# A change to a kernel

A Trainium2 kernel in raw Bass. Each change is traced through the code before it is run; then its result is given, and at the end why.

## The inputs

From the reference program:

~~~python
kernel_name = 'mk_adaln_attn_ffn_d1_seqx_r4_bd2cd5'
~~~

The reference program's inputs, by name, type and shape:

~~~text
x: float32 [16, 256, 256]
itok_B_0_8: int32 [16]
itok_B_0_15: int32 [16]
L0_cond_W1: float32 [10, 256, 64]
L0_cond_b1: float32 [10, 64]
L0_cond_W2: float32 [10, 64, 256]
L0_cond_b2: float32 [10, 256]
L0_cond_gamma: float32 [10, 256]
L0_cond_beta: float32 [10, 256]
L0_attn_segment_pos: int32 [2, 512]
L0_attn_Wq: float32 [256, 256]
L0_attn_Wk: float32 [16, 256]
L0_attn_Wv: float32 [16, 256]
L0_attn_Wf: float32 [256, 256]
L0_attn_bf: float32 [256]
L0_cond2_fc1_w: float32 [1024, 256]
L0_cond2_fc1_b: float32 [1024]
L0_cond2_fc2_w: float32 [192, 1024]
L0_cond2_fc2_b: float32 [192]
L0_cond2_experts_w: float32 [16, 64, 1024]
L0_cond2_experts_b: float32 [16, 64]
L0_ffn_w1_w: float32 [1024, 256]
L0_ffn_w1_s: float32 [1024]
L0_ffn_w2_w: float32 [1024, 256]
L0_ffn_w2_s: float32 [1024]
L0_ffn_h1_w: float32 [1024, 1024]
L0_ffn_h1_s: float32 [1024]
L0_ffn_h2_w: float32 [1024, 1024]
L0_ffn_h2_s: float32 [1024]
L0_ffn_w3_w: float32 [256, 1024]
L0_ffn_w3_s: float32 [256]
~~~

## The kernel

This version passes the check below. Parts that the changes do not touch are left out, as marked.

~~~python
from contextlib import ExitStack
import numpy as np
import concourse.bass as bass
from concourse import mybir
F32 = mybir.dt.float32
F32R = mybir.dt.float32r
BF16 = mybir.dt.bfloat16
I32 = mybir.dt.int32
U16 = mybir.dt.uint16
ALU = mybir.AluOpType
ACT = mybir.ActivationFunctionType
AX = mybir.AxisListType
P = 128
B, T, D = 16, 256, 256
KD = D // P
NT = T // P
TOK = B * T
L, A = 10, 64
NH, HD = 16, 16
NP = NH // 2
SLOT = 64
MAX_ROW = 3 * HD
HID = 1024
KH = HID // P
E, PART = 16, 64
SHARED = D - PART
EPS = 1e-5
QSCALE = HD ** -0.5
HEAD = 1
HEAD_STARTED = "xa_split expert_split y_ready yc_split out_ready unit_mm act_ready y_stored x1_stored x1_out out_stored c12_ready low_step".split()
TW = 512
TILES = TOK // TW
BT = TW // T
# ... lines 34 to 36 left out
FFN_COLS = W3_AT + KH * D
HALF = HID // 2
KB = HALF // P
PAIRS = TOK // (2 * TW)
CHUNKS = 2 * KB
A11, A12, A22, S1, S2, S3, S4, A21 = range(8)
STORED = 7
FACTORS = (A11, A12, S2, S3, A22, S1, S4)
PRODUCTS = len(FACTORS)
P1, P2, P6, P7, P4, P5, P3 = range(PRODUCTS)
OPERANDS = 2 * PRODUCTS + 4
OP_RING = 3
W_LOADS = 2 * 2 * PRODUCTS
W_RING = 7
W_PIECES = 6
CHECKED = CHUNKS + W_PIECES
HOMES = (dict(b11=0, b12=1, b21=2, b22=3, t1=0, t2=4, t3=1, t4=2, c11=5, c21=4, c22=1, c12=2),
         dict(b11=5, b12=2, b21=4, b22=1, t1=5, t2=0, t3=2, t4=4, c11=3, c21=0, c22=2, c12=4))
def operand_home(o):
    if o < 2 * PRODUCTS:
        return HOMES[o // PRODUCTS][("b11", "b21", "t2", "t3", "t4", "t1", "b22")[o % PRODUCTS]]
    return HOMES[1][("c11", "c21", "c22", "c12")[o - 2 * PRODUCTS]]
LATE = (2, 5)
FILLS = 6
UNITS = 2 * FILLS
PIECE = FFN_COLS // W_PIECES
def max_unit(u):
    return (0, 2 * u, 2) if u < 4 else (1, u - 4, 1)
def score_fill(f):
    if f in LATE:
        return 4 * LATE.index(f), 4, P, P
    return 2 * [0, 1, None, 2, 3][f], 2, 0, 0
def build(nc, x_t, x_tok, lang, expert, cond_w1, cond_w2, cond_vec, w_qv, w_k, w_f, b_f, ident_d, mask_d, key_row_d,
          fc1_w, fc1_b, fc2_w, fc2_b, exp_w, exp_b, ffn_d, hid_d, ffn_s, out_t):
    ctx = ExitStack()
    with ctx:
        def sb(name, shape, dt=F32, where=ctx):
            return where.enter_context(nc.sbuf_tensor(name, shape, dt))
        def sem(name):
            return ctx.enter_context(nc.semaphore(name))
        banks = [ctx.enter_context(nc.psum_tensor(f"bank{i}", [P, 512], F32)) for i in range(8)]
        ring, side, max_bank, score_bank = banks[0:2], banks[2:4], banks[4:6], banks[6:8]
        ffn_scratch = nc.dram_tensor("ffn_scratch", (P, FFN_COLS), F32).ap()
        hid_scratch = nc.dram_tensor("hid_scratch", (2, STORED, P, KB, HALF), F32).ap()
        x1_scratch = nc.dram_tensor("x1_scratch", (P, KD, TOK), F32).ap()
        y_scratch = nc.dram_tensor("y_scratch", (P, KD, TOK), F32).ap()
# ... lines 83 to 91 left out
        xa = yc = sb("tile_in", [P, KD, TW])
# ... lines 93 to 183 left out
        op_hi = sb("op_hi", [P, OP_RING, KB, TW], F32R, three)
        op_lo = sb("op_lo", [P, OP_RING, KB, TW], F32R, three)
# ... lines 186 to 191 left out
        block = ctx.enter_context(nc.Block())
        def is_first(n):
            return isinstance(n, int) and n == 0
        def all_iterations(eng, iteration):
            iteration(-1, 1, True, True, False, False)
            iteration(0, 0, True, True, True, False)
            with eng.Fori(0, (B - 4) // 2) as pair:
                for step in (1, 2):
                    iteration(2 * pair + step, step % 2, True, True, True, True)
            iteration(B - 3, 1, True, True, True, True)
            iteration(B - 2, 0, False, True, True, True)
            iteration(B - 1, 1, False, False, True, True)
        def settle(eng, name):
            eng.sem_inc(s[name], 1)
        @block.sync
        def _(sp):
            def load_front(n):
                l = sp.value_load(lang[0:1, bass.ds(n, 1)], min_val=0, max_val=L - 1)
                if not is_first(n):
                    sp.wait_ge(s["adapted_mm"], n)
                sp.dma_start(xt[:, :, :], x_t[:, :, bass.ds(n * T, T)]).then_inc(s["front_loaded"], 16)
                if is_first(n):
                    sp.wait_ge(s["row_made"], 2)
                sp.dma_start(w1c[:, :, 0:A], cond_w1[bass.ds(l, 1)].rearrange("a p k h -> p (a k) h")).then_inc(s["front_loaded"], 16)
                sp.dma_start(w2c[:, :], cond_w2[bass.ds(l, 1)].rearrange("a p h -> p (a h)")).then_inc(s["front_loaded"], 16)
                if not is_first(n):
                    sp.wait_ge(s["u_out"], n)
                    sp.wait_ge(s["norm_t_out"], n)
                    settle(sp, "sp_settled")
                sp.dma_start(xtok[:, :, :], x_tok[bass.ds(n, 1)].rearrange("a p t d -> p (a t) d")).then_inc(s["front_loaded"], 16)
                sp.dma_start(vec[:, :], cond_vec[bass.ds(l, 1)].rearrange("a p c -> p (a c)")).then_inc(s["front_loaded"], 16)
            def load_resid(b):
                if not is_first(b):
                    sp.wait_ge(s["x1_out"], HEAD + KD * b)
                sp.dma_start(resid[:, :, :], x_t[:, :, bass.ds(b * T, T)]).then_inc(s["resid_loaded"], 16)
            def move_maxima(n, odd):
                sp.wait_ge(s["max_t_out"], n + 1)
                settle(sp, "sp_settled")
                for par in range(2):
                    for part in range(2):
                        row, at = SLOT * par + MAX_ROW + part, (2 * par + part) * NP
                        sp.dma_start(q_t[odd][row:row + 1, :, :].bitcast(F32), m_t[at:at + NP, :].bitcast(F32)).then_inc(s["maxima_moved"], 16)
            def store_x1(b):
                sp.wait_ge(s["x1_out"], HEAD + KD * (b + 1))
                sp.dma_start(x1_scratch[:, :, bass.ds(b * T, T)], x1[:, :, :]).then_inc(s["x1_stored"], 16)
            def store_ffn():
                sp.dma_start(ffn_scratch[:, :], ffn_d).then_inc(s["ffn_copied"], 16)
            def load_ffn():
                sp.wait_ge(s["ffn_copied"], 16)
                sp.dma_start(ffn_w[:, :].bitcast(F32), ffn_scratch[:, :]).then_inc(s["ffn_loaded"], 16)
            load_front(0)
            sp.dma_start(ident[:, :], ident_d).then_inc(s["const_loaded"], 16)
            sp.dma_start(wqv[:, :, :], w_qv).then_inc(s["const_loaded"], 16)
            sp.dma_start(wk[:, :, :], w_k).then_inc(s["const_loaded"], 16)
            sp.dma_start(wf[:, :, :], w_f).then_inc(s["const_loaded"], 16)
            sp.dma_start(bf[:, :], b_f).then_inc(s["const_loaded"], 16)
            sp.dma_start(mask[:, :, :], mask_d).then_inc(s["const_loaded"], 16)
            sp.dma_start(key_row[:, :], key_row_d).then_inc(s["const_loaded"], 16)
            load_resid(0)
            sp.dma_start(fc1_raw[:, :], fc1_w[:, 0]).then_inc(s["raw_loaded"], 16)
            sp.dma_start(fc1_bias[:, :], fc1_b).then_inc(s["raw_loaded"], 16)
            sp.dma_start(scales[:, :], ffn_s).then_inc(s["raw_loaded"], 16)
            load_front(1)
            load_front(2)
            for c in range(2):
                sp.dma_start(comb[c][:, A11:A11 + 3, :], hid_d[c, :, 0:3, :]).then_inc(comb_loaded[c % 2], 16)
                sp.dma_start(comb[c][:, A21, :], hid_d[c, :, 3, :]).then_inc(comb_loaded[c % 2], 16)
            move_maxima(0, 0)
            load_front(3)
            move_maxima(1, 1)
            store_ffn()
            with sp.Fori(0, (B - 4) // 2) as pair:
                for step in (1, 2):
                    b = 2 * pair + step
                    load_front(b + 3)
                    store_x1(b - 1)
                    load_resid(b)
                    move_maxima(b + 1, 1 - step % 2)
            sp.wait_ge(s["x1_stored"], HEAD + 16 * BT)
            sp.dma_start(xa[:, :, :], x1_scratch[:, :, 0:TW]).then_inc(s["xa_loaded"], 16)
            for b in range(B - 3, B + 1):
                if b == B - 3:
                    load_ffn()
                store_x1(b - 1)
                if b < B:
                    load_resid(b)
                if b < B - 1:
                    move_maxima(b + 1, (b + 1) % 2)
                if b == B - 2:
                    sp.wait_ge(s["fc1_split"], 1)
                    sp.dma_start(fc1_raw[:, :], fc1_w[:, 1]).then_inc(s["raw_loaded"], 16)
            sp.wait_ge(s["x1_stored"], HEAD + 16 * B)
            sp.wait_ge(s["phase1_over"], 4)
            sp.dma_start(fc2_raw[:, :, :], fc2_w).then_inc(s["fc2_loaded"], 16)
            def load_expert(t):
                for j in range(BT):
                    e = sp.value_load(expert[0:1, bass.ds(t * BT + j, 1)], min_val=0, max_val=E - 1)
                    sp.dma_start(exp_raw[:, j], exp_w[bass.ds(e, 1)].rearrange("a p k h -> p (a k) h")).then_inc(s["expert_loaded"], 16)
                    sp.dma_start(fc2_bias[SHARED - P:P, 1 + j:2 + j], exp_b[bass.ds(e, 1)].rearrange("a p o -> p (a o)")).then_inc(s["bias_loaded"], 16)
            sp.dma_start(fc2_bias[:, 0:1], fc2_b[0]).then_inc(s["bias_loaded"], 16)
            for j in range(BT):
                sp.dma_start(fc2_bias[0:SHARED - P, 1 + j:2 + j], fc2_b[1, 0:SHARED - P]).then_inc(s["bias_loaded"], 16)
            def load_x(t):
                sp.wait_ge(s["xa_split"], HEAD + t)
                sp.dma_start(xa[:, :, :], x1_scratch[:, :, bass.ds(t * TW, TW)]).then_inc(s["xa_loaded"], 16)
            def cond2_tile(t, more):
                if not is_first(t):
                    sp.wait_ge(s["expert_split"], HEAD + BT * t)
                    sp.wait_ge(s["y_ready"], HEAD + (1 + BT) * t)
                    settle(sp, "sp_settled")
                load_expert(t)
                if more:
                    load_x(t + 1)
                else:
                    sp.wait_ge(s["xa_split"], HEAD + TILES)
                    sp.wait_ge(s["y_stored"], HEAD + 16)
                    sp.dma_start(yc[:, :, :], y_scratch[:, :, 0:TW]).then_inc(s["yc_loaded"], 16)
                sp.wait_ge(s["y_ready"], HEAD + (1 + BT) * (t + 1))
                sp.dma_start(y_scratch[:, :, bass.ds(t * TW, TW)], y[:, :, :]).then_inc(s["y_stored"], 16)
            with sp.Fori(0, TILES - 1) as t:
                cond2_tile(t, True)
            def load_y(t):
                sp.wait_ge(s["yc_split"], HEAD + t)
                sp.dma_start(yc[:, :, :], y_scratch[:, :, t * TW:(t + 1) * TW]).then_inc(s["yc_loaded"], 16)
            def load_w(pair, j):
                if j >= W_RING:
                    sp.wait_ge(s["h_mm"], KB * (2 * PRODUCTS * pair + (j - W_RING) // 2 + 1))
                elif pair:
                    sp.wait_ge(s["h_mm"], KB * (2 * PRODUCTS * (pair - 1) + (j + W_LOADS - W_RING) // 2 + 1))
                layer, i = divmod(j // 2, PRODUCTS)
                k = KB // 2 * (j % 2)
                sp.dma_start(w_ring[:, j % W_RING].bitcast(F32), hid_scratch[layer, FACTORS[i], :, k:k + KB // 2, :]).then_inc(w_loaded[j % W_RING], 16)
            def load_resid2(pair):
                if pair:
                    sp.wait_ge(s["out_ready"], HEAD + 2 * KD * pair)
                for half in range(2):
                    at = (2 * pair + half) * TW
                    sp.dma_start(resid2[:, half], x1_scratch[:, :, at:at + TW]).then_inc(s["resid2_loaded"], 16)
            sp.wait_ge(s["comb_stored"], 16 * CHUNKS)
            sp.wait_ge(s["comb_checked"], CHUNKS)
            sp.wait_ge(s["low_step"], HEAD + W_PIECES)
            for j in range(W_RING):
                load_w(0, j)
            cond2_tile(TILES - 1, False)
            load_y(1)
            sp.wait_ge(s["y_stored"], HEAD + 16 * TILES)
            sp.wait_ge(s["phase2_over"], 4)
            for pair in range(PAIRS):
                load_resid2(pair)
                for j in range(W_RING, W_LOADS):
                    load_w(pair, j)
                    if pair < PAIRS - 1 and j in (W_RING + 3, W_LOADS - 5):
                        load_y(2 * pair + (2 if j == W_RING + 3 else 3))
                if pair < PAIRS - 1:
                    for j in range(W_RING):
                        load_w(pair + 1, j)
                for half in range(2):
                    at = (2 * pair + half) * TW
                    sp.wait_ge(s["out_ready"], HEAD + KD * (2 * pair + half + 1))
                    sp.dma_start(out_t[:, :, at:at + TW], outs[:, :, :]).then_inc(s["out_stored"], 16)
            sp.wait_ge(s["out_stored"], HEAD + 16 * TILES)
        @block.gpsimd
        def _(pool):
            for name in HEAD_STARTED:
                pool.sem_inc(s[name], HEAD)
            nc.gpsimd.memset(q_parts[:, :, :, :], 0.0).then_inc(s["const_made"], 1)
            nc.gpsimd.memset(half[:, :], -0.5).then_inc(s["const_made"], 1)
            nc.gpsimd.memset(values_new[:, :, :], 0.0).then_inc(s["const_made"], 1)
            pool.wait_ge(s["const_made"], 3)
            nc.gpsimd.memset(values_new[:, :, HD:HD + 1], 1.0).then_inc(s["const_made"], 1)
            nc.gpsimd.memset(ones[:, :], 1.0).then_inc(s["const_made"], 1)
            pool.wait_ge(s["const_loaded"], 112)
            nc.gpsimd.tensor_copy(ident_b[:, :], ident[:, :]).then_inc(s["ident_made"], 1)
            def rstd_of(n):
                pool.wait_ge(s["veps_ready"], n + 1)
                if isinstance(n, int) and n == 0:
                    pool.wait_ge(s["const_made"], 5)
                nc.gpsimd.tensor_tensor(rstd[:, :], veps[:, :], half[:, :], ALU.pow).then_inc(s["rstd_ready"], 1)
            def high_again(n, t):
                pool.wait_ge(s["q_hi"], NT * n + t + 1)
                settle(pool, "pool_settled")
                nc.gpsimd.tensor_copy(q_parts[:, t, :, 2 * HD:3 * HD], q_parts[:, t, :, 0:HD]).then_inc(s["q_again"], 1)
            def move_keys(n, odd, late):
                pool.wait_ge(s["keys_low"], n + 1)
                pool.wait_ge(s["keys_out"], n + 1)
                if late:
                    pool.wait_ge(s["score_mm"], UNITS * (n - 1))
                settle(pool, "pool_settled")
                for par in range(2):
                    nc.gpsimd.tensor_scalar(keys[odd][:, par, :], keys_new[:, :].bitcast(F32), key_row[:, 1 + par:2 + par], None,
                                            ALU.mult).then_inc(s["keys_moved"], 1)
            def move_values(n, odd, late):
                pool.wait_ge(s["qv_out"], NT * (n + 1))
                if late:
                    pool.wait_ge(s["late_mm"], n - 1)
                settle(pool, "pool_settled")
                nc.gpsimd.tensor_copy(values[odd][:, :, :], values_new[:, :, :]).then_inc(s["values_moved"], 1)
            def causal(b, f):
                pool.wait_ge(s["exp_done"], UNITS * b + 2 * f + 2)
                settle(pool, "pool_settled")
                first = score_fill(f)[0]
                v = p1[:, first // 4] if f in LATE else p0[:, first // 2]
                v = v.rearrange("p a c t -> p (a c) t")[:, :, 0:P]
                nc.gpsimd.affine_select(out=v, in_=v, compare_op=ALU.is_ge, fill=0.0, base=0,
                                        pattern=[[0, v.shape[1]], [1, P]], channel_multiplier=-1).then_inc(s["masked"], 1)
# ... lines 397 to 416 left out
            rstd_of(0)
            move_keys(0, 0, False)
            high_again(0, 0)
            high_again(0, 1)
            def combine(c):
                pool.wait_ge(comb_loaded[c % 2], 32 * (c // 2 + 1))
                w = comb[c % 2]
                made = [(S1, A21, A22, ALU.add), (S2, S1, A11, ALU.subtract), (S3, A11, A21, ALU.subtract), (S4, A12, S2, ALU.subtract)]
                for i, (out, in0, in1, op) in enumerate(made):
                    if i:
                        pool.wait_ge(s["comb_made"], 4 * c + i)
                    nc.gpsimd.tensor_tensor(w[:, out, :], w[:, in0, :], w[:, in1, :], op).then_inc(s["comb_made"], 1)
# ... lines 429 to 433 left out
            pool.wait_ge(s["x1_stored"], HEAD + 16 * B)
            def cond2_tile(t, more):
                pool.wait_ge(s["expert_loaded"], 16 * BT * (t + 1))
                if t:
                    pool.wait_ge(s["unit_mm"], HEAD + (KH + KD) * t)
                settle(pool, "pool_settled")
                for j in range(BT):
                    nc.gpsimd.tensor_copy(fc2b_hi[:, :, j, SHARED - P:P], exp_raw[:, j]).then_inc(s["expert_hi"], 1)
                pool.wait_ge(s["expert_hi"], BT * (t + 1))
                for j in range(BT):
                    nc.gpsimd.tensor_tensor(fc2b_lo[:, :, j, SHARED - P:P], exp_raw[:, j], fc2b_hi[:, :, j, SHARED - P:P].bitcast(F32), ALU.subtract).then_inc(s["expert_split"], 1)
                if more:
                    combine(t + 1)
            for t in range(TILES):
                cond2_tile(t, t < TILES - 1)
            pool.wait_ge(s["expert_split"], HEAD + BT * TILES)
            pool.sem_inc(s["phase2_over"], 1)
        @block.scalar
        def _(act):
            def hidden(n):
                act.wait_ge(s["hidden_mm"], n + 1)
                nc.scalar.activation(h_t[0:A, :], side[0][0:A, 0:T], ACT.Relu, bias=vec[0:A, 4:5]).then_inc(s["hidden_out"], 1)
            def affine(n):
                act.wait_ge(s["norm_t_mm"], n + 1)
                for k in range(KD):
                    last = nc.scalar.activation(norm_t[:, k, :], side[0][:, k * T:(k + 1) * T], ACT.Identity,
                                                bias=vec[:, 2 + k:3 + k], scale=vec[:, k:k + 1])
                last.then_inc(s["norm_t_out"], 1)
            def queries_out(n, odd, t, j):
                act.wait_ge(s["q_t_mm"], 4 * n + 2 * t + j + 1)
                nc.scalar.activation(q_t[odd][:, 4 * j:4 * (j + 1), t * P:(t + 1) * P], ring[j][:, :].rearrange("p (c t) -> p c t", c=4),
                                     ACT.Copy).then_inc(s["q_t_out"], 1)
            def exponential(b, u):
                act.wait_ge(s["score_mm"], UNITS * b + u + 1)
                f, par = u // 2, u % 2
                first = score_fill(f)[0]
                dst = p1[:, first // 4, par] if f in LATE else p0[:, first // 2, par]
                nc.scalar.activation(dst.rearrange("p c t -> p (c t)"), score_bank[par][:, :], ACT.Exp).then_inc(s["exp_done"], 1)
            def products_out(b, late):
                act.wait_ge(s["late_mm" if late else "early_mm"], b + 1)
                g = 2 if late else 0
                nc.scalar.activation(pv[:, g:g + 2, :], ring[0 if late else 1][:, :].rearrange("p (g t) -> p g t", g=2),
                                     ACT.Copy).then_inc(s["late_out" if late else "early_out"], 1)
            def attention_out(b):
                act.wait_ge(s["att_t_mm"], b + 1)
                nc.scalar.activation(att_t[:, :, :], side[1][:, :].rearrange("p (k t) -> p k t", k=KD), ACT.Copy).then_inc(s["att_t_out"], 1)
            def maxima_out(n):
                act.wait_ge(s["max_t_mm"], n + 1)
                if not is_first(n):
                    act.wait_ge(s["maxima_moved"], 64 * n)
                nc.scalar.activation(m_t[:, :], max_bank[1][0:4 * NP, 0:T], ACT.Copy).then_inc(s["max_t_out"], 1)
# ... lines 485 to 518 left out
            def low_halves(w):
                return w.bitcast(U16).rearrange("p (n h) -> p n h", h=2)[:, :, 0]
            def load_chunk(c):
                act.wait_ge(s["comb_stored"], 16 * (c - 1))
                act.wait_ge(s["comb_checked"], c - 1)
                act.dma_start(comb[c % 2][:, A11:A11 + 3, :], hid_d[c, :, 0:3, :]).then_inc(comb_loaded[c % 2], 16)
                act.dma_start(comb[c % 2][:, A21, :], hid_d[c, :, 3, :]).then_inc(comb_loaded[c % 2], 16)
            def finish_chunk(c):
                act.wait_ge(s["comb_made"], 4 * (c + 1))
                layer, k = divmod(c, KB)
                if c:
                    act.wait_ge(s["comb_stored"], 16 * c)
                act.dma_start(hid_scratch[layer, :, :, k, :].rearrange("s p c -> p s c"), comb[c % 2][:, 0:STORED, :]).then_inc(s["comb_stored"], 16)
                if c:
                    act.wait_ge(s["comb_checked"], c)
                if c > 1:
                    act.wait_ge(s["low_step"], HEAD + c - 1)
                nc.scalar.activation(junk[:, :], low_halves(comb[c % 2][:, 0:STORED, :].rearrange("p s c -> p (s c)")), ACT.Copy,
                                     accum_out=low_sums[:, c:c + 1]).then_inc(s["comb_checked"], 1)
            def check_piece(t):
                act.wait_ge(s["comb_checked"], t + 2)
                nc.scalar.activation(junk[:, 0:PIECE], low_halves(ffn_w[:, t * PIECE:(t + 1) * PIECE]), ACT.Copy,
                                     accum_out=low_sums[:, t + CHUNKS:t + CHUNKS + 1]).then_inc(s["low_step"], 1)
# ... lines 542 to 545 left out
            act.wait_ge(s["ffn_loaded"], 16)
            def cond2_tile(t):
                for m in range(KH):
                    if m == 3 and t + 2 < CHUNKS:
                        load_chunk(t + 2)
                    act.wait_ge(s["unit_mm"], HEAD + (KH + KD) * t + m + 1)
                    if m >= 2:
                        act.wait_ge(s["act_ready"], HEAD + KH * t + m - 1)
                    else:
                        act.wait_ge(s["act_ready"], HEAD + KH * t)
                    nc.scalar.activation(g_raw[:, m % 2, :], banks[m % 6][:, :], ACT.Gelu, bias=fc1_bias[:, m:m + 1]).then_inc(s["raw_ready"], 1)
            for t in range(TILES):
# ... lines 558 to 560 left out
                if t < W_PIECES:
                    check_piece(t)
            act.wait_ge(s["raw_ready"], KH * TILES)
            act.sem_inc(s["phase2_over"], 1)
            act.wait_ge(s["phase2_over"], 4)
# ... lines 566 to 600 left out
            def y_high(t):
                act.wait_ge(s["yc_loaded"], 16 * (t + 1))
                act.wait_ge(s["in_mm"], 2 * KH * (t - 1))
                nc.scalar.activation(yc_hi[:, t % 2], yc[:, :, :], ACT.Copy).then_inc(s["yc_hi"], 1)
            def silu(pair, half, m):
                n = 2 * KH * pair + KH * half + m
                act.wait_ge(s["in_mm"], 2 * n + 1)
                if n >= 2:
                    act.wait_ge(s["prod_ready"], n - 1)
                nc.scalar.activation(sil[:, m % 2, :], banks[(2 * m) % 8][:, :], ACT.Silu, scale=SC_W1[:, m:m + 1]).then_inc(s["sil_ready"], 1)
# ... lines 611 to 613 left out
                def first_product(m):
                    act.wait_ge(s["h_mm"], KB * (PRODUCTS * run + P1) + m + 1)
                    act.wait_ge(s["c12_ready"], HEAD + KB * run)
                    nc.scalar.activation(u2[:, m, :], banks[m][:, :], ACT.Copy).then_inc(s["p1_out"], 1)
                def gelu(block, row, m, src, made):
                    nc.scalar.activation(x_blk[:, at[block], m], src, ACT.Gelu, scale=sc[:, KB * row + m:KB * row + m + 1]).then_inc(s[made], 1)
# ... lines 620 to 668 left out
        def _(dve):
            def add_adapted(n):
                dve.wait_ge(s["adapted_mm"], n + 1)
                nc.vector.tensor_tensor(u[:, :, :], side[1][:, :].rearrange("p (t d) -> p t d", t=NT), xtok[:, :, :], ALU.add).then_inc(s["u_out"], 1)
                dve.wait_ge(s["u_out"], n + 1)
                for t in range(NT):
                    nc.vector.bn_stats(stats[:, t, :], u[:, t, :]).then_inc(s["stats_ready"], 1)
                dve.wait_ge(s["stats_ready"], NT * (n + 1))
                settle(dve, "dve_settled")
                for t in range(NT):
                    nc.vector.bn_aggr(moments[:, t, :], stats[:, t, :]).then_inc(s["moments_ready"], 1)
                dve.wait_ge(s["moments_ready"], NT * (n + 1))
                nc.vector.tensor_scalar(veps[:, :], moments[:, :, 1], EPS, None, ALU.add).then_inc(s["veps_ready"], 1)
            def normalise(n):
                dve.wait_ge(s["rstd_ready"], n + 1)
                for t in range(NT):
                    nc.vector.tensor_scalar(norm[:, t, :], u[:, t, :], moments[:, t, 0:1], rstd[:, t:t + 1],
                                            ALU.subtract, ALU.mult).then_inc(s["norm_ready"], 1)
            def keys_of(n):
                dve.wait_ge(s["keys_mm"], n + 1)
                if not is_first(n):
                    dve.wait_ge(s["keys_moved"], 2 * n)
                src = side[0]
                nc.vector.tensor_scalar(keys_new[:, :], src[:, 0:T], key_row[:, 0:1], None, ALU.add).then_inc(s["keys_hi"], 1)
                dve.wait_ge(s["keys_hi"], n + 1)
                nc.vector.tensor_tensor(keys_new[32:64, :], src[32:64, 0:T], keys_new[32:64, :].bitcast(F32), ALU.subtract).then_inc(s["keys_low"], 1)
                nc.vector.tensor_tensor(keys_new[96:128, :], src[96:128, 0:T], keys_new[96:128, :].bitcast(F32), ALU.subtract).then_inc(s["keys_out"], 1)
            def queries_of(n, t):
                dve.wait_ge(s["qv_mm"], NT * n + t + 1)
                if not is_first(n):
                    dve.wait_ge(s["values_moved"], n)
                src = max_bank[0] if t else side[1]
                q = src[:, 0:D].rearrange("p (h c) -> p h c", h=NH)
                nc.vector.tensor_scalar(q_parts[:, t, :, 0:HD].bitcast(F32R), q, QSCALE, None, ALU.mult).then_inc(s["q_hi"], 1)
                dve.wait_ge(s["q_hi"], NT * n + t + 1)
                nc.vector.scalar_tensor_tensor(out=q_parts[:, t, :, HD:2 * HD].bitcast(F32R), in0=q, scalar=QSCALE, in1=q_parts[:, t, :, 0:HD],
                                               op0=ALU.mult, op1=ALU.subtract).then_inc(s["q_low"], 1)
                nc.vector.tensor_copy(values_new[:, t, 0:HD], src[:, D:D + HD]).then_inc(s["qv_out"], 1)
            def maximum(n, u):
                dve.wait_ge(s["max_mm"], UNITS * n + u + 1)
                t, first, pairs = max_unit(u)
                nc.vector.tensor_reduce(neg_max[:, t, first:first + pairs, :].rearrange("p c a -> p (c a)"),
                                        max_bank[u % 2][:, :].rearrange("p (c k) -> p c k", c=2 * pairs),
                                        AX.X, ALU.max, negate=True).then_inc(s["max_out"], 1)
            def split_fc1(k):
                dve.wait_ge(s["raw_loaded"], 48 + 16 * k)
                nc.vector.tensor_copy(fc1_hi[:, k, :], fc1_raw[:, :]).then_inc(s["fc1_hi_made"], 1)
                dve.wait_ge(s["fc1_hi_made"], k + 1)
                nc.vector.tensor_tensor(fc1_lo[:, k, :], fc1_raw[:, :], fc1_hi[:, k, :].bitcast(F32), ALU.subtract).then_inc(s["fc1_split"], 1)
            def split_maxima(b):
                dve.wait_ge(s["max_out"], UNITS * (b + 1))
                nm = neg_max[:, :, :, :].rearrange("p t c a -> p t a c")
                nc.vector.tensor_copy(m2[:, :, :, 0, :].bitcast(F32R), nm).then_inc(s["m2_hi"], 1)
                dve.wait_ge(s["m2_hi"], b + 1)
                nc.vector.tensor_tensor(m2[:, :, :, 1, :].bitcast(F32R), nm, m2[:, :, :, 0, :], ALU.subtract).then_inc(s["m2_ready"], 1)
            def attention(b, t):
                dve.wait_ge(s["pv_t_mm"], NT * b + t + 1)
                o = side[t][:, :].rearrange("p (h c) -> p h c", h=NH)
                nc.vector.reciprocal(recip[:, t, :], o[:, :, HD]).then_inc(s["recip_done"], 1)
                dve.wait_ge(s["recip_done"], NT * b + t + 1)
                nc.vector.tensor_tensor(att[:, t, :].rearrange("p (h c) -> p h c", h=NH), o[:, :, 0:HD],
                                        recip[:, t, :].rearrange("p (h c) -> p h c", c=1).broadcast_to([P, NH, HD]), ALU.mult).then_inc(s["att_out"], 1)
            def add_residual(b):
                dve.wait_ge(s["resid_loaded"], 16 * (b + 1))
                dve.wait_ge(s["x1_stored"], HEAD + 16 * b)
                dve.wait_ge(s["proj_mm"], b + 1)
                for m in range(KD):
                    nc.vector.scalar_tensor_tensor(out=x1[:, m, :], in0=side[0][:, m * T:(m + 1) * T], scalar=bf[:, m:m + 1], in1=resid[:, m, :],
                                                   op0=ALU.add, op1=ALU.add).then_inc(s["x1_out"], 1)
# ... lines 738 to 773 left out
            def split_x(t):
                dve.wait_ge(s["xa_loaded"], 16 * (t + 1))
                if not is_first(t):
                    dve.wait_ge(s["unit_mm"], HEAD + (KH + KD) * (t - 1) + KH)
                nc.vector.tensor_copy(xa_hi[:, :, :], xa[:, :, :]).then_inc(s["xa_hi"], 1)
                dve.wait_ge(s["xa_hi"], t + 1)
                nc.vector.tensor_tensor(xa_lo[:, :, :], xa[:, :, :], xa_hi[:, :, :].bitcast(F32), ALU.subtract).then_inc(s["xa_split"], 1)
            nc.vector.memset(w1c[:, :, :], 0.0).then_inc(s["row_made"], 1)
            nc.vector.memset(h_t[A:A + 1, :], 1.0).then_inc(s["row_made"], 1)
# ... lines 783 to 800 left out
            def y_low(t):
                dve.wait_ge(s["yc_hi"], t + 1)
                nc.vector.tensor_tensor(yc_lo[:, t % 2], yc[:, :, :], yc_hi[:, t % 2].bitcast(F32), ALU.subtract).then_inc(s["yc_split"], 1)
            def split_first_y():
                dve.wait_ge(s["yc_loaded"], 16)
                dve.wait_ge(s["unit_mm"], HEAD + (KH + KD) * (TILES - 1) + KH)
                nc.vector.tensor_copy(yc_hi[:, 0], yc[:, :, :]).then_inc(s["yc_hi"], 1)
                y_low(0)
            def split_fc2b():
                for j in range(BT):
                    nc.vector.tensor_copy(fc2b_hi[:, :, j, 0:SHARED - P], fc2_raw[:, :, P:SHARED]).then_inc(s["fc2_hi_made"], 1)
                dve.wait_ge(s["fc2_hi_made"], 1 + BT)
                for j in range(BT):
                    nc.vector.tensor_tensor(fc2b_lo[:, :, j, 0:SHARED - P], fc2_raw[:, :, P:SHARED], fc2b_hi[:, :, j, 0:SHARED - P].bitcast(F32),
                                            ALU.subtract).then_inc(s["fc2_split"], 1)
            def fold_low():
                dve.wait_ge(s["comb_checked"], CHUNKS)
                dve.wait_ge(s["low_step"], HEAD + W_PIECES)
                nc.vector.tensor_reduce(low_top[:, :], low_sums[:, :], AX.X, ALU.max).then_inc(s["low_step"], 1)
                dve.wait_ge(s["low_step"], HEAD + W_PIECES + 1)
                nc.vector.tensor_scalar(low_bits[:, :], low_top[:, :], 1.0, None, ALU.min).then_inc(s["bits_max"], 1)
            def cond2_tile(t, more):
                if not more:
                    fold_low()
                for m in range(KH):
                    dve.wait_ge(s["raw_ready"], KH * t + m + 1)
                    nc.vector.tensor_copy(g_hi[:, m, :], g_raw[:, m % 2, :]).then_inc(s["hi_ready"], 1)
                    dve.wait_ge(s["hi_ready"], KH * t + m + 1)
                    nc.vector.tensor_tensor(g_lo[:, m, :], g_raw[:, m % 2, :], g_hi[:, m, :].bitcast(F32), ALU.subtract).then_inc(s["act_ready"], 1)
                if more:
                    if is_first(t):
                        split_fc2b()
                    split_x(t + 1)
                else:
                    dve.wait_ge(s["bits_summed"], 1)
                    nc.vector.tensor_copy(low_count[:, :], banks[2][0:1, 0:1]).then_inc(s["flag_ready"], 1)
                    split_first_y()
                dve.wait_ge(s["bias_loaded"], 16 * (1 + BT) + 16 * BT * (t + 1))
                if not is_first(t):
                    dve.wait_ge(s["y_stored"], HEAD + 16 * t)
                dve.wait_ge(s["unit_mm"], HEAD + (KH + KD) * t + KH + 1)
                nc.vector.tensor_scalar(y[:, 0, :], banks[6][:, :], fc2_bias[:, 0:1], None, ALU.add).then_inc(s["y_ready"], 1)
                dve.wait_ge(s["unit_mm"], HEAD + (KH + KD) * t + KH + 2)
                for j in range(BT):
                    nc.vector.tensor_scalar(y[:, 1, j * T:(j + 1) * T], banks[7][:, j * T:(j + 1) * T], fc2_bias[:, 1 + j:2 + j], None, ALU.add).then_inc(s["y_ready"], 1)
            def split_fc2a():
                dve.wait_ge(s["fc2_loaded"], 16)
                nc.vector.tensor_copy(fc2a_hi[:, :, :], fc2_raw[:, :, 0:P]).then_inc(s["fc2_hi_made"], 1)
                dve.wait_ge(s["fc2_hi_made"], 1)
                nc.vector.tensor_tensor(fc2a_lo[:, :, :], fc2_raw[:, :, 0:P], fc2a_hi[:, :, :].bitcast(F32), ALU.subtract).then_inc(s["fc2_split"], 1)
            split_fc2a()
            cond2_tile(0, True)
            with dve.Fori(1, TILES - 1) as t:
                cond2_tile(t, True)
            cond2_tile(TILES - 1, False)
            dve.wait_ge(s["y_ready"], HEAD + 3 * TILES)
            dve.wait_ge(s["flag_ready"], 1)
            dve.sem_inc(s["phase2_over"], 1)
            dve.wait_ge(s["phase2_over"], 4)
            def low(pair, o, k):
                dve.wait_ge(s["op_hi"], KB * (OPERANDS * pair + o) + k + 1)
                nc.vector.tensor_tensor(op_lo[:, o % OP_RING, k], x_blk[:, operand_home(o), k], op_hi[:, o % OP_RING, k].bitcast(F32),
                                        ALU.subtract).then_inc(s["op_ready"], 1)
            def gated(pair, half, m):
                n = 2 * KH * pair + KH * half + m
                dve.wait_ge(s["sil_ready"], n + 1)
                dve.wait_ge(s["in_mm"], 2 * n + 2)
                block = HOMES[0][("b11", "b12", "b21", "b22")[2 * (m // KB) + half]]
                nc.vector.scalar_tensor_tensor(out=x_blk[:, block, m % KB], in0=banks[(2 * m + 1) % 8][:, :], scalar=SC_W2[:, m:m + 1],
                                               in1=sil[:, m % 2, :], op0=ALU.mult, op1=ALU.mult).then_inc(s["prod_ready"], 1)
            def hidden_layer(pair, layer):
                run, at, o = 2 * pair + layer, HOMES[layer], PRODUCTS * layer
                def product_done(i, m):
                    dve.wait_ge(s["h_mm"], KB * (PRODUCTS * run + i) + m + 1)
# ... lines 875 to 882 left out
                        dve.wait_ge(s["x22_ready"], KB * (run - 1) + k + 1)
                    else:
                        dve.wait_ge(s["prod_ready"], 2 * KH * pair + 3 * KB + k + 1)
                    dve.wait_ge(s["t1_ready"], KB * run + k + 1)
                    nc.vector.tensor_tensor(x_blk[:, at["t2"], k], x_blk[:, at["b22"], k], x_blk[:, at["t1"], k], ALU.subtract).then_inc(s["t2_ready"], 1)
                for k in range(KB):
                    low(pair, o + P6, k)
                    nc.vector.tensor_tensor(x_blk[:, at["t3"], k], x_blk[:, at["b22"], k], x_blk[:, at["b12"], k], ALU.subtract).then_inc(s["t3_ready"], 1)
                for k in range(KB):
                    nc.vector.tensor_tensor(x_blk[:, at["t4"], k], x_blk[:, at["b21"], k], x_blk[:, at["t2"], k], ALU.subtract).then_inc(s["t4_ready"], 1)
                    low(pair, o + P7, k)
                for m in range(KB):
                    low(pair, o + P4, m)
                    product_done(P6, m)
                    dve.wait_ge(s["p1_out"], KB * run + m + 1)
                    nc.vector.tensor_tensor(u2[:, m, :], banks[4 + m][:, :], u2[:, m, :], ALU.add).then_inc(s["u2_ready"], 1)
                for m in range(KB):
                    low(pair, o + P5, m)
                    product_done(P7, m)
                    dve.wait_ge(s["u2_ready"], KB * run + m + 1)
                    nc.vector.tensor_tensor(u3[:, m, :], banks[m][:, :], u2[:, m, :], ALU.add).then_inc(s["u3_ready"], 1)
                if layer == 0 and pair < PAIRS - 1:
                    y_low(2 * pair + 2)
                for m in range(KB):
                    low(pair, o + P3, m)
                    product_done(P4, m)
                    dve.wait_ge(s["u3_ready"], KB * run + m + 1)
                    dve.wait_ge(s["t4_ready"], KB * run + m + 1)
                    nc.vector.tensor_tensor(x_blk[:, at["c21"], m], banks[4 + m][:, :], u3[:, m, :], ALU.add).then_inc(s["c21_ready"], 1)
                for m in range(KB):
                    low(pair, o + PRODUCTS, m)
                    product_done(P5, m)
                    nc.vector.tensor_tensor(x_blk[:, at["c22"], m], banks[m][:, :], u3[:, m, :], ALU.add).then_inc(s["c22_ready"], 1)
                for m in range(KB):
                    low(pair, o + PRODUCTS + 1, m)
                    product_done(P3, m)
                    nc.vector.tensor_tensor(x_blk[:, at["c12"], m], banks[m][:, :], u2[:, m, :], ALU.add).then_inc(s["c12_ready"], 1)
            for pair in range(PAIRS):
                for m in range(KH):
                    gated(pair, 0, m)
                    if m == 3:
                        y_low(2 * pair + 1)
                for m in range(KH):
                    gated(pair, 1, m)
                    if m:
                        low(pair, (m - 1) // KB, (m - 1) % KB)
                low(pair, 1, KB - 1)
                hidden_layer(pair, 0)
                hidden_layer(pair, 1)
                for o in (2 * PRODUCTS + 2, 2 * PRODUCTS + 3):
                    for k in range(KB):
                        low(pair, o, k)
                dve.wait_ge(s["resid2_loaded"], 32 * (pair + 1))
                for half in range(2):
                    if pair or half:
                        dve.wait_ge(s["out_stored"], HEAD + 16 * (2 * pair + half))
                    for m in range(KD):
                        dve.wait_ge(s["out_mm"], KD * (2 * pair + half) + m + 1)
                        nc.vector.scalar_tensor_tensor(out=outs[:, m, :], in0=banks[4 + 2 * half + m][:, :], scalar=SC_W3[:, m:m + 1], in1=resid2[:, half, m, :],
                                                       op0=ALU.mult, op1=ALU.add).then_inc(s["out_ready"], 1)
        @block.tensor
        def _(pe):
            mm = nc.tensor.matmul
            def adapter_in(n, tail):
                pe.wait_ge(s["front_loaded"], 80 * (n + 1))
                if not is_first(n):
                    pe.wait_ge(s["keys_out"], n)
                    if tail:
                        pe.wait_ge(s["x1_out"], HEAD + KD * (n - 3))
                for k in range(KD):
                    last = mm(side[0][:, 0:T], w1c[:, k, :], xt[:, k, :], start=k == 0, stop=k == KD - 1)
                last.then_inc(s["hidden_mm"], 1)
            def adapter_out(n):
                pe.wait_ge(s["hidden_out"], n + 1)
                if not is_first(n):
                    pe.wait_ge(s["qv_out"], NT * (n - 1) + 1)
                for t in range(NT):
                    last = mm(side[1][:, t * D:(t + 1) * D], h_t[:, t * P:(t + 1) * P], w2c[:, :], start=True, stop=True)
                last.then_inc(s["adapted_mm"], 1)
            def norm_transposed(n, tail):
                pe.wait_ge(s["norm_ready"], NT * (n + 1))
                if tail:
                    pe.wait_ge(s["att_out"], NT * (n - 3) + 1)
                for k in range(KD):
                    for t in range(NT):
                        last = nc.tensor.transpose(side[0][:, k * T + t * P:k * T + (t + 1) * P], norm[:, t, k * P:(k + 1) * P], ident[:, :])
                last.then_inc(s["norm_t_mm"], 1)
            def project_keys(n):
                pe.wait_ge(s["norm_t_out"], n + 1)
                for k in range(KD):
                    last = mm(side[0][:, 0:T], wk[:, k, :], norm_t[:, k, :], start=k == 0, stop=k == KD - 1)
                last.then_inc(s["keys_mm"], 1)
            def project_queries(n, t, tail):
                if t == 0:
                    if tail:
                        pe.wait_ge(s["att_t_out"], n - 2)
                elif not is_first(n):
                    pe.wait_ge(s["max_out"], UNITS * n)
                dst = max_bank[0] if t else side[1]
                for k in range(KD):
                    last = mm(dst[:, 0:D + HD], norm_t[:, k, t * P:(t + 1) * P], wqv[:, k, :], start=k == 0, stop=k == KD - 1)
                last.then_inc(s["qv_mm"], 1)
# ... lines 985 to 998 left out
            def max_scores(n, odd, u):
# ... lines 1000 to 1003 left out
                if u == 0:
                    pe.wait_ge(s["keys_moved"], 2 * (n + 1))
                    pe.wait_ge(s["qv_out"], NT * (n + 1))
                elif u == 1 and not is_first(n):
                    pe.wait_ge(s["max_t_out"], n)
                elif u >= 2:
# ... lines 1010 to 1014 left out
                diag = dst[:, :].rearrange("p (h k) -> p h k", k=seen)[:, :, seen - P:seen]
                mm(diag, ident_b[:, :], mask[:, 0:2 * pairs, :], start=False, stop=True).then_inc(s["max_mm"], 1)
            def maxima_transposed(n):
                pe.wait_ge(s["m2_ready"], n + 1)
                for t in range(NT):
                    last = nc.tensor.transpose(max_bank[1][0:4 * NP, t * P:(t + 1) * P], m2[:, t].rearrange("p a i c -> p (a i c)"), ident[:, :])
                last.then_inc(s["max_t_mm"], 1)
            def scores(b, odd, u):
                if u == 0:
                    pe.wait_ge(s["maxima_moved"], 64 * (b + 1))
                if u >= 2 or not is_first(b):
                    pe.wait_ge(s["exp_done"], UNITS * b + u - 1)
                first, pairs, k0, q0 = score_fill(u // 2)
                par = u % 2
                mm(score_bank[par][:, :].rearrange("p (c t) -> p c t", c=pairs), keys[odd][:, par, k0:k0 + P], q_t[odd][:, first:first + pairs, q0:T],
                   start=True, stop=True).then_inc(s["score_mm"], 1)
            def products(b, odd, late, maxima):
                pe.wait_ge(s["masked"], FILLS * b + (6 if late else 3))
# ... lines 1033 to 1067 left out
            def attention_transposed(b):
                pe.wait_ge(s["att_out"], NT * (b + 1))
                for k in range(KD):
                    for t in range(NT):
                        last = nc.tensor.transpose(side[1][:, k * T + t * P:k * T + (t + 1) * P], att[:, t, k * P:(k + 1) * P], ident[:, :])
                last.then_inc(s["att_t_mm"], 1)
            def project_out(b, front):
                pe.wait_ge(s["att_t_out"], b + 1)
                if front:
                    pe.wait_ge(s["keys_out"], b + 4)
                for m in range(KD):
                    for k in range(KD):
                        last = mm(side[0][:, m * T:(m + 1) * T], wf[:, k, m * P:(m + 1) * P], att_t[:, k, :], start=k == 0, stop=k == KD - 1)
                last.then_inc(s["proj_mm"], 1)
# ... lines 1082 to 1177 left out
            pe.sem_inc(s["phase1_over"], 1)
            def cond2_tile(t, more):
                pe.wait_ge(s["xa_split"], HEAD + t + 1)
                for m in range(KH):
                    if m == 2:
                        pe.wait_ge(s["x1_out"], HEAD + KD * B)
                    elif m >= 6:
                        pe.wait_ge(s["raw_ready"], KH * t + m - 5)
                    cols = slice(m * P, (m + 1) * P)
                    passes = [(w, v, k) for w, v in ((fc1_hi, xa_hi), (fc1_hi, xa_lo), (fc1_lo, xa_hi)) for k in range(KD)]
                    for i, (w, v, k) in enumerate(passes):
                        last = mm(banks[m % 6][:, :], w[:, k, cols], v[:, k, :], start=i == 0, stop=i == len(passes) - 1)
                    last.then_inc(s["unit_mm"], 1)
                if not more:
                    pe.wait_ge(s["raw_ready"], KH * t + 3)
                    pe.wait_ge(s["bits_max"], 1)
                    mm(banks[2][0:1, 0:1], low_bits[:, :], ones[:, :], start=True, stop=True).then_inc(s["bits_summed"], 1)
                pe.wait_ge(s["y_ready"], HEAD + (1 + BT) * t)
                pe.wait_ge(s["fc2_split"], 1)
                for k in range(KH):
                    pe.wait_ge(s["act_ready"], HEAD + KH * t + k + 1)
                    for i, (w, v) in enumerate(((fc2a_hi, g_hi), (fc2a_hi, g_lo), (fc2a_lo, g_hi))):
                        last = mm(banks[6][:, :], w[:, k, :], v[:, k, :], start=k == 0 and i == 0, stop=k == KH - 1 and i == 2)
                last.then_inc(s["unit_mm"], 1)
                pe.wait_ge(s["expert_split"], HEAD + BT * (t + 1))
                pe.wait_ge(s["fc2_split"], 1 + BT)
                for j in range(BT):
                    for k in range(KH):
                        for i, (w, v) in enumerate(((fc2b_hi, g_hi), (fc2b_hi, g_lo), (fc2b_lo, g_hi))):
                            last = mm(banks[7][:, j * T:(j + 1) * T], w[:, k, j, :], v[:, k, j * T:(j + 1) * T],
                                      start=k == 0 and i == 0, stop=k == KH - 1 and i == 2)
                last.then_inc(s["unit_mm"], 1)
# ... lines 1210 to 1214 left out
            def ffn(dt):
                def read(w):
                    return w if dt is F32R else w.bitcast(dt)
                def w_at(at, k, width, m):
                    return read(ffn_w[:, at + k * width + m * P:at + k * width + (m + 1) * P])
                def unit(bank, at, m, half):
                    for k in range(KD):
                        for v in (yc_hi, yc_lo):
                            last = mm(bank, w_at(at, k, HID, m), read(v[:, half, k, :]), start=k == 0 and v is yc_hi, stop=k == KD - 1 and v is yc_lo)
                    last.then_inc(s["in_mm"], 1)
# ... lines 1225 to 1275 left out
                with pe.Fori(0, PAIRS) as pair:
                    for half in range(2):
                        pe.wait_ge(s["yc_split"], HEAD + 2 * pair + half + 1)
                        for m in range(KH):
# ... lines 1280 to 1282 left out
                            elif n == 2:
                                pe.wait_ge(s["y_ready"], HEAD + (1 + BT) * TILES)
                                pe.wait_ge(s["out_ready"], HEAD + 2 * KD * pair)
                            elif n >= 4:
# ... lines 1287 to 1303 left out
def tiles(a):
    a = np.ascontiguousarray(a)
    return np.ascontiguousarray(a.reshape(-1, P, a.shape[-1]).transpose(1, 0, 2))
def kernel(**inputs):
# ... lines 1308 to 1354 left out
    for name, v in a.items():
        v = np.ascontiguousarray(v)
        arrays[f"in_{name}"] = v
        args[name] = nc.dram_tensor(f"in_{name}", v.shape, mybir.dt.from_np(v.dtype), kind="ExternalInput").ap()
    out_t = nc.dram_tensor("out_t", (P, KD, TOK), F32, kind="ExternalOutput").ap()
# ... lines 1360 to 1364 left out
~~~

## The check

Each version is built for the chip and then run in the instruction-level simulator with its race detector on. The run must end, and the outputs must be finite and agree with the reference within bounds. A version can fail by a data race, a semaphore race, a deadlock, NaN or inf, wrong values, a read of memory that it has not written, or a refusal by the build. The simulator fills memory that was never written with NaN and refuses most reads of bytes that still belong to an earlier tile. The race detector takes semaphore waits and drains, with what follows from them, as order. Queue order serves between TensorE's matmuls and transposes, except in the row-tile case below; on another engine it does not order a compute instruction's write after an earlier compute instruction's read, whatever the distance. It also counts as data races, when nothing orders them, two engines on one PSUM bank and 32-partition quadrant, reads included; two matmuls from different row tiles of one tiling mode into one bank and quadrant; and two Pool instructions in which different Q7 cores both read or both write the same 16 partitions, the cores being counted from each operand's start partition. A wait on an engine's compute instruction covers its earlier compute instructions. Most reads of SBUF or PSUM bytes last written under another tensor's name are refused, padding included.

## Change 1, to the kernel above

~~~diff
--- before.py
+++ after.py
@@ -283,33 +283,31 @@
             sp.wait_ge(s["x1_stored"], HEAD + 16 * B)
             sp.wait_ge(s["phase1_over"], 4)
             sp.dma_start(fc2_raw[:, :, :], fc2_w).then_inc(s["fc2_loaded"], 16)
-            def load_expert(t):
-                for j in range(BT):
-                    e = sp.value_load(expert[0:1, bass.ds(t * BT + j, 1)], min_val=0, max_val=E - 1)
+            def expert_ids(t):
+                return [sp.value_load(expert[0:1, t * BT + j:t * BT + j + 1], min_val=0, max_val=E - 1) for j in range(BT)]
+            def load_expert(t, ids):
+                if t:
+                    sp.wait_ge(s["expert_split"], HEAD + BT * t)
+                for j, e in enumerate(ids):
                     sp.dma_start(exp_raw[:, j], exp_w[bass.ds(e, 1)].rearrange("a p k h -> p (a k) h")).then_inc(s["expert_loaded"], 16)
+            def load_expert_bias(t, ids):
+                if t:
+                    sp.wait_ge(s["y_ready"], HEAD + (1 + BT) * t)
+                    settle(sp, "sp_settled")
+                for j, e in enumerate(ids):
                     sp.dma_start(fc2_bias[SHARED - P:P, 1 + j:2 + j], exp_b[bass.ds(e, 1)].rearrange("a p o -> p (a o)")).then_inc(s["bias_loaded"], 16)
+            ids = expert_ids(0)
+            load_expert(0, ids)
             sp.dma_start(fc2_bias[:, 0:1], fc2_b[0]).then_inc(s["bias_loaded"], 16)
             for j in range(BT):
                 sp.dma_start(fc2_bias[0:SHARED - P, 1 + j:2 + j], fc2_b[1, 0:SHARED - P]).then_inc(s["bias_loaded"], 16)
+            load_expert_bias(0, ids)
             def load_x(t):
                 sp.wait_ge(s["xa_split"], HEAD + t)
-                sp.dma_start(xa[:, :, :], x1_scratch[:, :, bass.ds(t * TW, TW)]).then_inc(s["xa_loaded"], 16)
-            def cond2_tile(t, more):
-                if not is_first(t):
-                    sp.wait_ge(s["expert_split"], HEAD + BT * t)
-                    sp.wait_ge(s["y_ready"], HEAD + (1 + BT) * t)
-                    settle(sp, "sp_settled")
-                load_expert(t)
-                if more:
-                    load_x(t + 1)
-                else:
-                    sp.wait_ge(s["xa_split"], HEAD + TILES)
-                    sp.wait_ge(s["y_stored"], HEAD + 16)
-                    sp.dma_start(yc[:, :, :], y_scratch[:, :, 0:TW]).then_inc(s["yc_loaded"], 16)
+                sp.dma_start(xa[:, :, :], x1_scratch[:, :, t * TW:(t + 1) * TW]).then_inc(s["xa_loaded"], 16)
+            def store_y(t):
                 sp.wait_ge(s["y_ready"], HEAD + (1 + BT) * (t + 1))
-                sp.dma_start(y_scratch[:, :, bass.ds(t * TW, TW)], y[:, :, :]).then_inc(s["y_stored"], 16)
-            with sp.Fori(0, TILES - 1) as t:
-                cond2_tile(t, True)
+                sp.dma_start(y_scratch[:, :, t * TW:(t + 1) * TW], y[:, :, :]).then_inc(s["y_stored"], 16)
             def load_y(t):
                 sp.wait_ge(s["yc_split"], HEAD + t)
                 sp.dma_start(yc[:, :, :], y_scratch[:, :, t * TW:(t + 1) * TW]).then_inc(s["yc_loaded"], 16)
@@ -327,13 +325,22 @@
                 for half in range(2):
                     at = (2 * pair + half) * TW
                     sp.dma_start(resid2[:, half], x1_scratch[:, :, at:at + TW]).then_inc(s["resid2_loaded"], 16)
+            for t in range(TILES - 1):
+                load_x(t + 1)
+                ids = expert_ids(t + 1)
+                load_expert(t + 1, ids)
+                store_y(t)
+                load_expert_bias(t + 1, ids)
+            sp.wait_ge(s["xa_split"], HEAD + TILES)
+            sp.wait_ge(s["y_stored"], HEAD + 16)
+            sp.dma_start(yc[:, :, :], y_scratch[:, :, 0:TW]).then_inc(s["yc_loaded"], 16)
             sp.wait_ge(s["comb_stored"], 16 * CHUNKS)
             sp.wait_ge(s["comb_checked"], CHUNKS)
             sp.wait_ge(s["low_step"], HEAD + W_PIECES)
             for j in range(W_RING):
                 load_w(0, j)
-            cond2_tile(TILES - 1, False)
             load_y(1)
+            store_y(TILES - 1)
             sp.wait_ge(s["y_stored"], HEAD + 16 * TILES)
             sp.wait_ge(s["phase2_over"], 4)
             for pair in range(PAIRS):
~~~

### Trace

**Step 1. The diff, in order.**
- Hunk 1a: `load_expert` becomes `expert_ids` (two `value_load`s), `load_expert` (waits on `expert_split`, writes `exp_raw`, increments `expert_loaded`) and `load_expert_bias` (waits on `y_ready`, settles, writes `fc2_bias[64:128]`, increments `bias_loaded`).
- Hunk 1b: tile 0's expert weights are issued before the fixed `fc2_bias` loads, and its bias after them.
- Hunk 1c: `load_x` and `store_y` use Python slices. The `Fori` over 7 tiles and the SP `cond2_tile` go.
- Hunk 2: an unrolled loop, t = 0..6, issues `load_x(t+1)`, ids, `load_expert(t+1)`, `store_y(t)`, `load_expert_bias(t+1)`. The first `yc` load then precedes the comb waits and `load_w`, and `load_y(1)` precedes `store_y(7)`.

Constants: TILES = 4096/512 = 8, BT = 2, KH = 8, KD = 2, SHARED = 192.

**Step 2. Does the early `exp_raw` load overwrite data in use?** For tile 1 SP waits for `expert_split >= HEAD + 2`, that is 3. Pool increments this twice per tile, on the two `fc2b_lo` subtractions, which are the last readers of `exp_raw`. The `fc2b_hi` copies are earlier Pool instructions, and Pool also waits on `expert_hi`. Tile 4 needs HEAD + 8, tile 7 needs HEAD + 14. The wait covers both kinds of reader. Write after write is ordered too, because Pool waited for `expert_loaded >= 32 * (t + 1)` before its reads.

**Step 3. Can `expert_loaded` be met by the wrong DMAs?** The Trainium skill's DMA page warns that transfers sharing a semaphore can fill one another's count. Tile 0 contributes 32, and tile 1's loads start only after Pool has passed its wait for 32 and split. The same holds at 160 for tile 4 and 256 for tile 7. No later increment can meet an earlier wait.

**Step 4. Pool now gets its weights sooner. Are `fc2b_hi` and `fc2b_lo` still protected?** Pool's own wait is `unit_mm >= HEAD + (KH + KD) * t`: HEAD + 10 for tile 1, HEAD + 70 for tile 7. That is the last bank 7 matmul of the previous tile. DVE's `split_fc2b` writes columns 0:64 while Pool writes 64:128. The old `y_ready` wait was not needed here, since Pool has its own guard. `combine(t + 1)` may also run sooner, but it waits on `comb_loaded`; SP loads chunk 1 in phase 1, and ACT guards the later chunks' loads with `comb_stored` and `comb_checked`.

**Step 5. `fc2_bias`.** For tile 0 the increments are one shared load, two of rows 0:64 and two of rows 64:128, 80 in all. DVE waits for `16 * 3 + 32 = 80`. Tile 1 waits for 112, tile 7 for 304, and the issued totals match. The bias for t+1 is written after `y_ready >= HEAD + 3 * (t + 1)`. The three increments per tile sit on the three instructions that read the bias. That orders both the bytes and the semaphore.

**Step 6. `xa`.** Trip 0 waits for `xa_split >= HEAD + 1`, then loads tile 1. Trip 3 waits for HEAD + 4, trip 6 for HEAD + 7 before tile 7. `xa_split` is on DVE's low subtraction, after the high copy. The source `x1_scratch` was fully stored at SP's wait for `x1_stored >= HEAD + 256`. DVE's earlier access to the next tile is held from `xa_hi` by `unit_mm >= HEAD + 10 * (t - 1) + 8`. The move is safe.

**Step 7. Does the loop order deadlock?** Trip 0: `expert_split` HEAD + 2 needs only tile 0's weights, already issued. `store_y(0)` needs the biases for tile 0, also issued. Trip 3: splitting tile 3's expert needs PE to finish tile 2, which needs y 0 and 1, whose biases and stores were issued in trips 0 and 1. `store_y(3)` needs bias 3 (trip 2) and `y_stored >= HEAD + 48` (stores 0 to 2). Trip 6 needs bias 6 from trip 5 and stores 0 to 5. Every need points to an SP instruction already issued.

**Step 8. The tail waits.** `xa_split >= HEAD + 8` comes from `split_x(7)` in DVE's tile 6. The comb and `low_step` waits formerly stood before tile 7's expert load, so SP now owes other engines less at that point. Lines 558 to 560, where `finish_chunk` is presumably called, are left out. Its printed body needs `combine(7)`, which Pool does after tile 6, and no SP load that comes later. `load_w(0, j)` for j < 7 still follows `y_ready >= HEAD + 21`.

**Step 9. Is `load_y(1)` ahead of `store_y(7)` circular or stale?** It waits for `yc_split >= HEAD + 1`, from `split_first_y`. That runs in DVE's tile 7 before y 7 is computed. It needs `yc_loaded` 16, already issued, `unit_mm >= HEAD + 78`, and the folded flag. Neither needs `store_y(7)`, so there is no cycle. The source is `y_scratch` columns 512:1024, written by store 1. SP's only explicit wait is HEAD + 16, so which line orders store 1? SP passed `y_ready >= HEAD + 21` in `store_y(6)`. DVE produced that only after `y_stored >= HEAD + 96`, which means stores 0 to 5 had completed; each was issued after DVE waited for its predecessor. Store 1 is therefore ordered.

**Step 10. `yc` reuse.** Tile 0 of y overwrites `tile_in` after the last `xa_split`. `load_y(1)` overwrites it after `y_low(0)`, and the high copy is earlier on DVE. DVE waits for `yc_loaded` 16 before the second load can start, so 32 cannot be mixed in. ACT's `y_high(1)` waits for 32.

**Step 11. The last store.** `store_y(7)` waits for HEAD + 24, then SP waits for `y_stored >= HEAD + 128` before `load_resid2`. Those lines keep their order. `phase2_over` never counted SP, before or after.

**Step 12. Registers and legality.** The two ids are live together across waits, and unrolling makes 16 expert `value_load`s where the text had 4. `load_front` likewise holds `l` across a wait. Register limits are not in the printed lines, and the Trainium skill does not say; this stays a small risk. The slice shapes equal the `bass.ds` ones. `settle` only increments `sp_settled`, for which no printed line waits, so its absence before the `exp_raw` loads removes no order.

**Step 13. Forecast.** No fault follows from the printed lines. The riskiest new access is `load_y(1)` reading store 1's columns before y 7 exists. `dve.wait_ge(s["y_stored"], HEAD + 16 * t)`, reached through `store_y(6)`'s wait, closes it. The residual doubt is the build's handling of the unrolled register values. The version is expected to pass.

Verdict before the run: it passes the check (chance of passing: 84 in 100).

### Result

The version failed with a data race.

~~~text
RaceCondition: Single-core race (core 0)
WRITE(op_lo) without proper synchronization with prior op READ(y) that updates y_stored to 129, but this WRITE only waited on y_stored >= 113. The prior op is SDMA packets on HWDGE queue of SP (qSPDynamicHW) engines 0,1,2,3,4,5,6,7,8,9,10,11,12,13,14,15 (#253 on engine 0).
Prior Instruction I-827 :  SP DMACopy wait:S[y_ready]>=25 out=[dt.float32@y_scratch_set+3584:[[4096, 256], [1, 1], [1, 512]]] in=[dt.float32@y_set:[[1024, 128], [512, 2], [1, 512]]] queue=qSPDynamicHW mode=Copy oob_is_err=True cce_op=AluOpType.bypass single_packet=False ant_dge_precooked=False  update:S[y_stored]+=16
Current Instruction I-4407 : DVE TensorTensor wait:S[op_hi]>=8 out=[dt.float32r@op_lo_set+3584:[[6144, 128], [1, 512]]] in=[dt.float32@x_blk_set+5632:[[12288, 128], [1, 512]], dt.float32@op_hi_set+3584:[[6144, 128], [1, 512]]] op=AluOpType.subtract  update:S[op_ready]++1
~~~

## Trying a fix

The message sets DVE's write of `op_lo` at +3584, which is `low(0, 1, 3)`, against SP's last store: it waits for `y_ready >= 25` (HEAD + 24), reads `y` and takes `y_stored` to 129 (HEAD + 128). DVE's latest wait is 113, HEAD + 16 * 7 in tile 7. The two names share bytes. Before the change `load_y(1)` followed `store_y(7)`; on each ring its writes came after the store's reads, and DVE learned of them through `yc_loaded` 32, `yc_hi` and `y_low(1)`. Moving `load_y(1)` ahead removed that order, and `phase2_over` does not count SP. A repair must order the last store before phase three's writes over `y`. A DVE wait before its `phase2_over` increment serves all the waiting engines and keeps the early `load_y(1)`.

~~~diff
--- before.py
+++ after.py
@@ -863,4 +863,5 @@
             dve.wait_ge(s["y_ready"], HEAD + 3 * TILES)
             dve.wait_ge(s["flag_ready"], 1)
+            dve.wait_ge(s["y_stored"], HEAD + 16 * TILES)
             dve.sem_inc(s["phase2_over"], 1)
             dve.wait_ge(s["phase2_over"], 4)
~~~

The wait for 129 covers the final store's reads before DVE can write `op_lo`, and the barrier passes this on. No later increment of `y_stored` is printed. SP reaches `store_y(7)` after `load_y(1)`, which needs only `yc_split` 2 from tile 7, so no cycle arises. `y` appears to lie wholly inside `op_lo`, since the slice before +3584 raised nothing. A later fault from the other moved loads remains possible but unlikely. Chance of passing: 90 in 100.

The patched version passed the check.

The run confirms that the added wait orders the last store before the `op_lo` write; the patched version was not run on a chip. It cures the fault but orders more than `low` needs, giving up the overlap of that store with the start of phase three. DVE could wait just before its first `low`. The engines that wait for `phase2_over` are SP, ACT and DVE. The link from `yc_loaded` to `yc_hi` assumes an unprinted `y_high(1)` call.

## Why change 1 failed

The Trainium skill's DMA page supplies the rule: when a later descriptor on one engine's queue completes, an earlier one there has finished reading. Before the change, that let the completion of `load_y(1)` cover the last store's read of `y` on every ring the two DMAs shared. On a chip nothing orders the pair in the failing version either. A late read would store wrong `y`, but the DVE write comes after much matmul work, so actual harm is a matter of timing and was not run.

The trace in hindsight. Step 13 is false: it expects the version to pass, and it names the read of store 1's columns as the riskiest access, while the access that raced was DVE's write over `y`. Step 7 has a harmless slip: the bias of tile 0 is issued before the loop, not in trip 0 or 1. Step 11 is true as far as it goes but incomplete: "Those lines keep their order" was tested only for SP's own wait before `load_resid2`. Its remark that "`phase2_over` never counted SP" was the warning. Step 9 examined the swap of `load_y(1)` and `store_y(7)` only for a cycle and for stale data, and never asked what the old order gave. Its finding about store 1 holds. No step asked who overwrites `y` once the phase ends. The printed `sb("op_lo", ..., three)` hints at phase-scoped buffers, and in the failing version no printed DVE line after `phase2_over` waits for the store. The overlap of the buffers is not in the printed code and is known from the message; the lost order can be read in the printed lines.

To carry over. When a change moves a DMA ahead of another on the same queue, check which engines relied on the later one's semaphore to cover the earlier one's read. Follow the source buffer into the next phase that reuses its bytes.
